# Moving the last unit's magnitude and comparison work earlier, across the ScalarE and VectorE schedules

A Trainium2 kernel in raw Bass, reviewed for correctness before it was run.

## The reference

~~~python
import numpy as np
import jax
import jax.numpy as jnp
def _softmax(x, axis=-1):
    return jax.nn.softmax(x, axis=axis)
def _gelu(x):
    return jax.nn.gelu(x, approximate=True)
def _silu(x):
    return jax.nn.silu(x)
def _sigmoid(x):
    return jax.nn.sigmoid(x)
def _layernorm(x, axis=-1, eps=1e-05):
    m = jnp.mean(x, axis=axis, keepdims=True)
    v = jnp.var(x, axis=axis, keepdims=True)
    return (x - m) / jnp.sqrt(v + eps)
def _scatter_add(tgt, idx, src, axis=0):
    return tgt.at[idx].add(src)
def _segment_sum(src, seg, n):
    return jax.ops.segment_sum(src, seg, n)
kernel_name = 'mk_adaln_ffn_d1_seqx_r8_c01dde'
def setup_inputs(seed: int=0):
    np.random.seed(seed)
    _w = jnp.asarray
    def _rec_inputs():
        import jax
        import jax.numpy as jnp
        _rk = jax.random.key(seed)
        x = -7.109e-05 + 0.9999 * jax.random.normal(jax.random.fold_in(_rk, 1), (32, 32, 256), jnp.float32)
        _lenS = 32 - jax.random.randint(jax.random.fold_in(_rk, 7), (32,), 0, max(1, 32 // 4) + 1, jnp.int32)
        _lenS2 = 32 - jax.random.randint(jax.random.fold_in(_rk, 8), (32,), 0, max(1, 32 // 4) + 1, jnp.int32)
        itok_B_1_198 = jax.random.randint(jax.random.fold_in(_rk, 11), (32,), 1, 199, jnp.int32)
        return (x, itok_B_1_198)
    x, itok_B_1_198 = _rec_inputs()
    def _L0_cond_setup():
        import jax, jax.numpy as jnp
        import numpy as np
        B, C, T = (128, 32, 256)
        S, D = (200, 32)
        key = jax.random.key(seed)
        k1, k2, k3 = jax.random.split(key, 3)
        x = jax.random.normal(k1, (B, C, T), dtype=jnp.float32)
        conditions = jax.random.randint(k2, (B,), 0, S, dtype=jnp.int64)
        weights = jax.random.normal(k3, (S, C, D), dtype=jnp.float32) / jnp.sqrt(jnp.float32(C))
        return {'x': x, 'conditions': conditions, 'weights': weights}
    _L0_cond_all = _L0_cond_setup()
    _L0_cond_in = {k: v for k, v in _L0_cond_all.items() if k in ('weights',)}
    del _L0_cond_all
    def _L0_ffn_setup():
        import jax, jax.numpy as jnp
        import numpy as np
        def _sparsify_2to4(h):
            B, S, I = h.shape
            g = h.reshape(B, S, I // 4, 4)
            a = jnp.abs(g)
            _, idx = jax.lax.top_k(a, 2)
            pos = jnp.arange(4)
            mask = (pos == idx[..., 0:1]) | (pos == idx[..., 1:2])
            return (g * mask.astype(g.dtype)).reshape(B, S, I)
        key = jax.random.key(seed)
        k1, k2, k3, k4 = jax.random.split(key, 4)
        B, S, H, I = (4, 256, 256, 1024)
        x = jax.random.normal(k1, (B, S, H), dtype=jnp.float32)
        w_gate = jax.random.normal(k2, (H, I), dtype=jnp.float32) / np.sqrt(H)
        w_up = jax.random.normal(k3, (H, I), dtype=jnp.float32) / np.sqrt(H)
        w_down = jax.random.normal(k4, (I, H), dtype=jnp.float32) / np.sqrt(I)
        return {'x': x, 'w_gate': w_gate, 'w_up': w_up, 'w_down': w_down}
    _L0_ffn_all = _L0_ffn_setup()
    _L0_ffn_in = {k: v for k, v in _L0_ffn_all.items() if k in ('w_gate', 'w_up', 'w_down')}
    del _L0_ffn_all
    return {'x': x, 'itok_B_1_198': itok_B_1_198, 'L0_cond_weights': _L0_cond_in['weights'], 'L0_ffn_w_gate': _L0_ffn_in['w_gate'], 'L0_ffn_w_up': _L0_ffn_in['w_up'], 'L0_ffn_w_down': _L0_ffn_in['w_down']}
def reference(x, itok_B_1_198, L0_cond_weights, L0_ffn_w_gate, L0_ffn_w_up, L0_ffn_w_down):
    import jax
    import jax.numpy as jnp
    def _L0_cond_ref(x, conditions, weights):
        import jax, jax.numpy as jnp
        import numpy as np
        B, C, T = (128, 32, 256)
        S, D = (200, 32)
        w = weights[conditions]
        return jnp.einsum('bct,bcd->bdt', x, w)
    def _L0_ffn_ref(x, w_gate, w_up, w_down):
        import jax, jax.numpy as jnp
        import numpy as np
        def _sparsify_2to4(h):
            B, S, I = h.shape
            g = h.reshape(B, S, I // 4, 4)
            a = jnp.abs(g)
            _, idx = jax.lax.top_k(a, 2)
            pos = jnp.arange(4)
            mask = (pos == idx[..., 0:1]) | (pos == idx[..., 1:2])
            return (g * mask.astype(g.dtype)).reshape(B, S, I)
        h = jax.nn.silu(jnp.einsum('bsh,hi->bsi', x, w_gate)) * jnp.einsum('bsh,hi->bsi', x, w_up)
        h_sparse = _sparsify_2to4(h)
        return jnp.einsum('bsi,ih->bsh', h_sparse, w_down)
    x = x + _L0_ffn_ref(_L0_cond_ref(x, itok_B_1_198, L0_cond_weights), L0_ffn_w_gate, L0_ffn_w_up, L0_ffn_w_down)
    return x
_drawn_inputs = setup_inputs
def setup_inputs(seed=0):
    import zlib
    import numpy as np
    out = dict(_drawn_inputs(seed))
    spreads = {}
    factors = {}
    for name, (base, spread) in spreads.items():
        noise = np.random.default_rng([zlib.crc32(name.encode()), seed]).standard_normal(out[name].shape)
        drawn = base * np.exp(spread * noise) if base else spread * noise
        out[name] = jnp.asarray(drawn.astype(out[name].dtype))
    for name, factor in factors.items():
        out[name] = (out[name] * factor).astype(out[name].dtype)
    return out
~~~

## The kernel before

This version passed the check below.

~~~python
import concourse.bass as bass
from concourse import mybir
from contextlib import ExitStack
def adaln_ffn(nc: bass.Bass, x: bass.AP, cond: bass.AP, cond_w: bass.AP, w_gate: bass.AP,
              w_up: bass.AP, w_down: bass.AP, out: bass.AP):
    f32 = mybir.dt.float32
    f32r = mybir.dt.float32r
    bf16 = mybir.dt.bfloat16
    i32 = mybir.dt.int32
    ALU = mybir.AluOpType
    ACT = mybir.ActivationFunctionType
    P = 128
    B, C, T = x.shape
    S, _, D = cond_w.shape
    I = w_gate.shape[1]
    NB = P // C
    NG = B // NB
    KT = T // P
    M = 4
    NQ = I // (M * P)
    NH = 2
    TH = B * D // NH
    GH = NG // NH
    UNITS = [(half, q) for half in range(NH) for q in range(NQ)]
    PAIRS = len(UNITS) * M
    RING = 3
    BANKS = 8
    WARM_START = 17
    LAST = len(UNITS) - 1
    SPLIT = [0, 2]
    DOWN_AFTER = {14: [0], 15: [1]}
    HI, LO = 0, 1
    EARLY = 1
    x_v = x.rearrange("(g b) c t -> (b c) g t", b=NB)
    out_v = out.rearrange("(g b) c t -> (b c) g t", b=NB)
    gate_v = w_gate.rearrange("(k p) (q n) -> p k q n", p=P, q=NQ)
    up_v = w_up.rearrange("(k p) (q n) -> p k q n", p=P, q=NQ)
    down_v = w_down.rearrange("(q p j) h -> p q (j h)", q=NQ, j=M)
    table_v = cond_w.rearrange("s c d -> s (c d)")
    ctx = ExitStack()
    with ctx:
        def sb(name, shape, dt):
            return ctx.enter_context(nc.sbuf_tensor(name, shape, dt))
        def sem(name):
            return ctx.enter_context(nc.semaphore(name))
        x_sb = sb("x_sb", [P, NG, T], f32)
        cond_sb = sb("cond_sb", [B, 1], i32)
        raw_w = [sb("gate_raw", [P, NQ, KT, M * P], f32), sb("up_raw", [P, NQ, KT, M * P], f32)]
        down_raw = sb("down_raw", [P, NQ, M * T], f32)
        w_hl = [sb("gate_hl", [P, 2, NQ, KT, M, P], f32r), sb("up_hl", [P, 2, NQ, KT, M, P], f32r)]
        down_hl = sb("down_hl", [P, 2, M * T], f32r)
        h_hl = sb("h_hl", [P, len(SPLIT), 2, M, TH], f32r)
        y_hl = sb("y_hl", [P, 2, NH, KT, TH], f32r)
        warm = sb("warm", [P, TH], bf16)
        silu = sb("silu", [P, 3, TH], f32)
        h = sb("h", [P, len(UNITS), M, TH], f32)
        a = sb("a", [P, 2, M, TH], f32)
        mix_row = h[0:B, 1, 0:2].rearrange("b m t -> b (m t)")
        mix_c = h[0:C, 1, 2:4].rearrange("c m t -> c (m t)").rearrange("c (d b) -> c d b", b=B)
        mix_diag = a[:, 1, 0:2].rearrange("p m t -> p (m t)").rearrange(
            "p (g b d) -> p g b d", g=NG, b=NB)
        wins = sb("wins", [P, 3, 2, TH], bf16)
        far = sb("far", [P, 2, TH], bf16)
        score = sb("score", [P, 2, TH], bf16)
        near3 = sb("near3", [P, 2, TH], bf16)
        limit = sb("limit", [P, 2, 2, TH], bf16)
        bank = [ctx.enter_context(nc.psum_tensor(f"bank{i}", [P, TH], f32)) for i in range(BANKS)]
        cond_in = sem("cond_in")
        x_in = [sem(f"x_in{i}") for i in range(NH)]
        w_in = [[sem(f"gate_in{q}") for q in range(NQ)], [sem(f"up_in{q}") for q in range(NQ)]]
        down_in = sem("down_in")
        gather_sent = sem("gather_sent")
        mix_in = sem("mix_in")
        zero_done = sem("zero_done")
        diag_done = sem("diag_done")
        mixed = sem("mixed")
        y_hi = sem("y_hi")
        y_lo = sem("y_lo")
        w_hi = sem("w_hi")
        w_lo = sem("w_lo")
        pair_done = sem("pair_done")
        silu_done = sem("silu_done")
        h_done = sem("h_done")
        abs_done = sem("abs_done")
        chain = sem("chain")
        near_done = sem("near_done")
        near3_done = sem("near3_done")
        masked = sem("masked")
        down_done = sem("down_done")
        out_done = sem("out_done")
        down_hi = sem("down_hi")
        down_lo = sem("down_lo")
        h_hi = sem("h_hi")
        h_lo = sem("h_lo")
        warm_zero = sem("warm_zero")
        table_loaded = sem("table_loaded")
        stored = sem("stored")
        block = ctx.enter_context(nc.Block())
        def gate_bank(n):
            return bank[2 * (n % RING)]
        def up_bank(n):
            return bank[2 * (n % RING) + 1]
        def y_bank(k):
            return bank[2 * RING + k]
        def down_bank(g):
            return bank[2 * RING + g] if g < 2 else bank[2 * ((PAIRS - RING + g // 2 - 1) % RING) + g % 2]
        W_ORDER = [(q, w) for q in range(NQ) for w in range(2)]
        @block.sync
        def _(sp):
            sp.dma_start(cond_sb[:], cond.rearrange("(b one) -> b one", one=1)).then_inc(cond_in, 16)
            sp.wait_ge(gather_sent, 1)
            sp.dma_start(raw_w[1][:, 0], up_v[:, :, 0, :]).then_inc(w_in[1][0], 16)
            sp.dma_start(raw_w[0][:, 1], gate_v[:, :, 1, :]).then_inc(w_in[0][1], 16)
            sp.dma_start(raw_w[1][:, 1], up_v[:, :, 1, :]).then_inc(w_in[1][1], 16)
            sp.dma_start(x_sb[:, GH:NG, :], x_v[:, GH:NG, :]).then_inc(x_in[1], 16)
            sp.dma_start(down_raw[:], down_v).then_inc(down_in, 16)
            for g in range(NG):
                sp.wait_ge(out_done, g + 1)
                sp.dma_start(out_v[:, g, :], x_sb[:, g, :]).then_inc(stored, 16)
            sp.wait_ge(stored, 16 * NG)
        @block.gpsimd
        def _(pool):
            nc.gpsimd.memset(warm[:], 0.0).then_inc(warm_zero, 1)
            nc.gpsimd.memset(mix_diag, 0.0).then_inc(zero_done, 1)
            pool.wait_ge(cond_in, 16)
            nc.gpsimd.indirect_dma_start(
                out=mix_row, out_offset=None, in_=table_v,
                in_offset=bass.IndirectOffsetOnAxis(ap=cond_sb[:], axis=0),
                engine_sem=gather_sent,
            ).then_inc(mix_in, 16)
        @block.scalar
        def _(act):
            act.dma_start(x_sb[:, 0:GH, :], x_v[:, 0:GH, :]).then_inc(x_in[0], 16)
            if EARLY:
                act.dma_start(raw_w[0][:, 0, 0], gate_v[:, 0, 0, :]).then_inc(w_in[0][0], 16)
            act.wait_ge(gather_sent, 1)
            if EARLY:
                act.dma_start(raw_w[0][:, 0, 1], gate_v[:, 1, 0, :]).then_inc(w_in[0][0], 16)
            else:
                act.dma_start(raw_w[0][:, 0], gate_v[:, :, 0, :]).then_inc(w_in[0][0], 16)
            def high_weights(q, w):
                act.wait_ge(w_in[w][q], 32 if EARLY and (q,w)==(0,0) else 16)
                for k in range(KT):
                    nc.scalar.activation(w_hl[w][:, HI, q, k], raw_w[w][:, q, k].rearrange("p (g j) -> p j g", j=M),
                                         ACT.Copy).then_inc(w_hi, 1)
            def high_y(half):
                for k in range(KT):
                    act.wait_ge(mixed, KT * half + k + 1)
                    nc.scalar.activation(y_hl[:, HI, half, k], y_bank(k)[:], ACT.Copy).then_inc(y_hi, 1)
            def gate_silu(n):
                act.wait_ge(pair_done, n + 1)
                if n >= 3:
                    act.wait_ge(h_done, n - 2)
                nc.scalar.activation(silu[:, n % 3], gate_bank(n)[:], ACT.Silu).then_inc(silu_done, 1)
            def absolute(n):
                u, j = divmod(n, M)
                act.wait_ge(h_done, n + 1)
                if j == 0 and u >= 2:
                    act.wait_ge(masked, 2 * (u - 1))
                nc.scalar.activation(a[:, u % 2, j], h[:, u, j], ACT.Abs).then_inc(abs_done, 1)
            def high_down():
                act.wait_ge(down_in, 16)
                nc.scalar.activation(down_hl[:, HI], down_raw[:, 0], ACT.Copy).then_inc(down_hi, 1)
            def high_h(u, i):
                act.wait_ge(masked, 2 * u + i + 1)
                nc.scalar.activation(h_hl[:, SPLIT.index(u), HI, i::2], h[:, u, i::2],
                                     ACT.Copy).then_inc(h_hi, 1)
            def triple(u):
                act.wait_ge(near_done, u + 2)
                nc.scalar.activation(near3[:], wins[:, 2], ACT.Copy, scale=3.0).then_inc(near3_done, 1)
            act.wait_ge(warm_zero, 1)
            nc.scalar.activation(silu[:, 0, 0:2], warm[:, 0:2], ACT.Silu).then_inc(table_loaded, 1)
            high_weights(0, 0)
            high_y(0)
            high_weights(0, 1)
            high_weights(1, 0)
            high_weights(1, 1)
            act.wait_ge(table_loaded, 1)
            for n in range(PAIRS):
                u, j = divmod(n, M)
                gate_silu(n)
                if u == 0:
                    absolute(n)
                elif j >= 1:
                    absolute(n - 1)
                if j == 0 and u >= 1:
                    triple(u - 1)
                if n == 1:
                    high_y(1)
                if j == M - 1 and u > 0:
                    if u - 1 in SPLIT:
                        high_h(u - 1, 0)
                    absolute(n)
                elif j == 0 and u - 2 in SPLIT:
                    high_h(u - 2, 1)
                if n == 2:
                    high_down()
            if LAST - 1 in SPLIT:
                high_h(LAST - 1, 1)
            triple(LAST)
        @block.vector
        def _(dve):
            steps = [0]
            def step(instruction):
                steps[0] += 1
                instruction.then_inc(chain, 1)
            def settle():
                dve.wait_ge(chain, steps[0])
            def diagonal():
                dve.wait_ge(mix_in, 16)
                step(nc.vector.transpose(mix_c, mix_row.rearrange("b (c d) -> b d c", c=C)))
                settle()
                dve.wait_ge(zero_done, 1)
                for b in range(NB):
                    last = nc.vector.tensor_copy(mix_diag[b * C:(b + 1) * C, :, b, :],
                                                 mix_c[:, :, b::NB].rearrange("c d g -> c g d"))
                    last.then_inc(diag_done, 1)
            def low_weights(q, w):
                dve.wait_ge(w_in[w][q], 32 if EARLY and (q,w)==(0,0) else 16)
                for k in range(KT):
                    dve.wait_ge(w_hi, KT * W_ORDER.index((q, w)) + k + 1)
                    nc.vector.tensor_tensor(w_hl[w][:, LO, q, k], raw_w[w][:, q, k].rearrange("p (g j) -> p j g", j=M),
                                            w_hl[w][:, HI, q, k].bitcast(f32), ALU.subtract).then_inc(w_lo, 1)
            def low_y(half):
                for k in range(KT):
                    dve.wait_ge(mixed, KT * half + k + 1)
                    dve.wait_ge(y_hi, KT * half + k + 1)
                    nc.vector.tensor_tensor(y_hl[:, LO, half, k], y_bank(k)[:],
                                            y_hl[:, HI, half, k].bitcast(f32), ALU.subtract).then_inc(y_lo, 1)
            def product(n):
                u, j = divmod(n, M)
                dve.wait_ge(silu_done, n + 1)
                nc.vector.tensor_tensor(h[:, u, j], up_bank(n)[:], silu[:, n % 3],
                                        ALU.mult).then_inc(h_done, 1)
            def compare_near(u):
                au = a[:, u % 2]
                dve.wait_ge(abs_done, M * (u + 1))
                dve.wait_ge(near3_done, u)
                nc.vector.tensor_tensor(wins[:, 2], au[:, 0::2], au[:, 1::2],
                                        ALU.is_ge).then_inc(near_done, 1)
            def compare_far(u, i):
                au = a[:, u % 2]
                settle()
                if i == 0:
                    step(nc.vector.tensor_tensor(wins[:, 0], au[:, 0:2], au[:, 2:4], ALU.is_ge))
                else:
                    step(nc.vector.tensor_tensor(wins[:, 1], au[:, 0:2], au[:, 3:1:-1], ALU.is_ge))
            def compare_early(j):
                if j == 2:
                    dve.wait_ge(abs_done, j)
                    nc.vector.tensor_tensor(wins[:, 2, 0], a[:, 0, 0], a[:, 0, 1], ALU.is_ge).then_inc(near_done, 1)
                dve.wait_ge(abs_done, j + 1)
                for i in (0, 1):
                    place = {(0, 2): (0, 0), (1, 3): (0, 1), (0, 3): (1, 0), (1, 2): (1, 1)}[i, j]
                    step(nc.vector.tensor_tensor(wins[:, place[0], place[1]], a[:, 0, i], a[:, 0, j], ALU.is_ge))
                if j == 3:
                    nc.vector.tensor_tensor(wins[:, 2, 1], a[:, 0, 2], a[:, 0, 3], ALU.is_ge).then_inc(near_done, 1)
            def sum_up(u):
                settle()
                step(nc.vector.tensor_tensor(far[:], wins[:, 0], wins[:, 1], ALU.add))
                settle()
                step(nc.vector.tensor_tensor(score[:, 0], far[:, 0], far[:, 1], ALU.add))
                settle()
                step(nc.vector.tensor_scalar(score[:, 1], score[:, 0], -1.0, 4.0, ALU.mult, ALU.add))
            def tally(u):
                settle()
                dve.wait_ge(near3_done, u + 1)
                if u >= 1:
                    dve.wait_ge(masked, 2 * u)
                step(nc.vector.tensor_tensor(limit[:, 0], score[:], near3[:], ALU.add))
                step(nc.vector.tensor_tensor(limit[:, 1], score[:], near3[:], ALU.subtract))
            def mask(u, i):
                settle()
                nc.vector.scalar_tensor_tensor(h[:, u, i::2], limit[:, i], (4.0, 1.0)[i], h[:, u, i::2],
                                               ALU.is_ge, ALU.mult).then_inc(masked, 1)
            def low_down():
                dve.wait_ge(down_hi, 1)
                nc.vector.tensor_tensor(down_hl[:, LO], down_raw[:, 0], down_hl[:, HI].bitcast(f32),
                                        ALU.subtract).then_inc(down_lo, 1)
            def low_h(u, i):
                su = SPLIT.index(u)
                dve.wait_ge(masked, 2 * u + i + 1)
                dve.wait_ge(h_hi, 2 * su + i + 1)
                nc.vector.tensor_tensor(h_hl[:, su, LO, i::2], h[:, u, i::2],
                                        h_hl[:, su, HI, i::2].bitcast(f32), ALU.subtract).then_inc(h_lo, 1)
            def output(g):
                dve.wait_ge(down_done, g + 1)
                nc.vector.tensor_tensor(x_sb[:, g, :], down_bank(g)[:, 0:T], x_sb[:, g, :],
                                        ALU.add).then_inc(out_done, 1)
            diagonal()
            low_weights(0, 0)
            low_y(0)
            low_weights(0, 1)
            low_weights(1, 0)
            low_weights(1, 1)
            for n in range(PAIRS):
                u, j = divmod(n, M)
                product(n)
                if n == 1:
                    low_y(1)
                elif n == 2:
                    compare_early(2)
                elif n == 3:
                    low_down()
                    compare_early(3)
                if u == 1:
                    if j == 0:
                        sum_up(0)
                    elif j == 1:
                        tally(0)
                        mask(0, 0)
                    elif j == 2:
                        mask(0, 1)
                    elif j == 3:
                        low_h(0, 0)
                elif u >= 2:
                    if j == 0:
                        compare_near(u - 1)
                        compare_far(u - 1, 0)
                        if u - 2 in SPLIT:
                            low_h(u - 2, 1)
                    elif j == 1:
                        compare_far(u - 1, 1)
                        sum_up(u - 1)
                    elif j == 2:
                        tally(u - 1)
                        mask(u - 1, 0)
                    elif j == 3:
                        mask(u - 1, 1)
                        if u - 1 in SPLIT:
                            low_h(u - 1, 0)
            compare_near(LAST)
            compare_far(LAST, 0)
            if LAST - 1 in SPLIT:
                low_h(LAST - 1, 1)
            compare_far(LAST, 1)
            sum_up(LAST)
            tally(LAST)
            mask(LAST, 0)
            mask(LAST, 1)
            for g in range(NG):
                output(g)
        @block.tensor
        def _(pe):
            def warm_up(times):
                for _ in range(times):
                    nc.tensor.matmul(bank[0][:], warm[:, 0:P], warm[:], start=True, stop=True)
            def mixing(half):
                pe.wait_ge(x_in[half], 16)
                if half > 0:
                    pe.wait_ge(y_lo, KT * half)
                pe.wait_ge(diag_done, NB)
                for k in range(KT):
                    for i in range(GH):
                        g = half * GH + i
                        last = nc.tensor.matmul(y_bank(k)[:, i * P:(i + 1) * P],
                                                x_sb[:, g, k * P:(k + 1) * P],
                                                mix_diag[:, g].rearrange("p b d -> p (b d)"),
                                                start=True, stop=True)
                    last.then_inc(mixed, 1)
            def split_product(dst, w, q, half, j):
                terms = [(s, m, k) for s, ms in ((HI, (HI, LO)), (LO, (HI,))) for k in range(KT) for m in ms]
                for i, (s, m, k) in enumerate(terms):
                    if half == 0 and j == 0:
                        pe.wait_ge(w_hi if s == HI else w_lo, KT * W_ORDER.index((q, w)) + k + 1)
                    if q == 0 and j == 0:
                        pe.wait_ge(y_hi if m == HI else y_lo, KT * half + k + 1)
                    last = nc.tensor.matmul(dst, w_hl[w][:, s, q, k, j], y_hl[:, m, half, k],
                                            start=i == 0, stop=i == len(terms) - 1)
                return last
            def gate_up(n):
                u, j = divmod(n, M)
                half, q = UNITS[u]
                if n >= RING:
                    pe.wait_ge(h_done, n - RING + 1)
                for w, dst in ((0, gate_bank(n)), (1, up_bank(n))):
                    last = split_product(dst[:], w, q, half, j)
                last.then_inc(pair_done, 1)
            def down(g, qs):
                half, i = divmod(g, GH)
                tokens = slice(i * P, (i + 1) * P)
                dst = down_bank(g)[:, 0:T]
                for q in qs:
                    u = half * NQ + q
                    if u in SPLIT:
                        assert q == 0
                        pe.wait_ge(h_lo, 2 * (SPLIT.index(u) + 1))
                        hs = h_hl[:, SPLIT.index(u)]
                    else:
                        pe.wait_ge(masked, 2 * (u + 1))
                    for j in range(M):
                        cols = slice(j * T, (j + 1) * T)
                        first, end = q == 0 and j == 0, q == NQ - 1 and j == M - 1
                        if u in SPLIT:
                            nc.tensor.matmul(dst, hs[:, HI, j, tokens], down_hl[:, HI, cols], start=first, stop=False)
                            nc.tensor.matmul(dst, hs[:, HI, j, tokens], down_hl[:, LO, cols], start=False, stop=False)
                            last = nc.tensor.matmul(dst, hs[:, LO, j, tokens], down_hl[:, HI, cols],
                                                    start=False, stop=end)
                        else:
                            last = nc.tensor.matmul(dst, h[:, u, j, tokens], down_raw[:, q, cols],
                                                    start=first, stop=end)
                if qs[-1] == NQ - 1:
                    last.then_inc(down_done, 1)
            pe.wait_ge(warm_zero, 1)
            warm_up(WARM_START)
            mixing(0)
            for n in range(PAIRS):
                if n == 2:
                    mixing(1)
                gate_up(n)
                for g in DOWN_AFTER.get(n, []):
                    if g == 0:
                        pe.wait_ge(down_in, 16)
                        pe.wait_ge(down_lo, 1)
                        pe.wait_ge(y_lo, KT * NH)
                    down(g, range(NQ))
            for g in (2, 3):
                pe.wait_ge(h_done, PAIRS - RING + 1)
                down(g, range(NQ))
            for q in range(NQ):
                for g in range(GH, NG):
                    if q == 0:
                        pe.wait_ge(h_done, PAIRS - RING + g // 2)
                    down(g, [q])
_INS = ["x", "itok_B_1_198", "L0_cond_weights", "L0_ffn_w_gate", "L0_ffn_w_up", "L0_ffn_w_down"]
def kernel(**inputs):
    import numpy as _np
    import concourse.bacc as _bacc
    from concourse import mybir as _mybir
    from concourse.bass_utils import run_bass_kernel_spmd as _run
    nc = _bacc.Bacc("TRN2", target_bir_lowering=False, num_devices=1)
    arrays, args = {}, []
    for name in _INS:
        array = _np.ascontiguousarray(inputs[name])
        arrays[f"in_{name}"] = array
        args.append(nc.dram_tensor(f"in_{name}", array.shape, _mybir.dt.from_np(array.dtype),
                                   kind="ExternalInput").ap())
    out = nc.dram_tensor("out", inputs["x"].shape, _mybir.dt.float32, kind="ExternalOutput").ap()
    adaln_ffn(nc, *args, out)
    result = _run(nc, [arrays], core_ids=[0])
    return result.results[0]["out"]
~~~

## The change

The change shortens the tail after the final gate/up pair. For the last unit, ScalarE takes each absolute value in the same trip as its product, instead of taking the first three one trip later. VectorE then compares channels as they become ready, through a generalised `compare_early(u, j)` that previously served unit 0 only. The whole-unit `compare_near` and `compare_far` calls after the loop go away, and `triple` waits for the extra `near_done` increment that the last unit now makes.

~~~diff
--- before.py
+++ after.py
@@ -165,9 +165,9 @@
                 act.wait_ge(masked, 2 * u + i + 1)
                 nc.scalar.activation(h_hl[:, SPLIT.index(u), HI, i::2], h[:, u, i::2],
                                      ACT.Copy).then_inc(h_hi, 1)
             def triple(u):
-                act.wait_ge(near_done, u + 2)
+                act.wait_ge(near_done, u + 2 + (u == LAST))
                 nc.scalar.activation(near3[:], wins[:, 2], ACT.Copy, scale=3.0).then_inc(near3_done, 1)
             act.wait_ge(warm_zero, 1)
             nc.scalar.activation(silu[:, 0, 0:2], warm[:, 0:2], ACT.Silu).then_inc(table_loaded, 1)
             high_weights(0, 0)
@@ -178,20 +178,21 @@
             act.wait_ge(table_loaded, 1)
             for n in range(PAIRS):
                 u, j = divmod(n, M)
                 gate_silu(n)
-                if u == 0:
+                if u in (0, LAST):
+                    if u == LAST and j==0: absolute(n-1)
                     absolute(n)
                 elif j >= 1:
                     absolute(n - 1)
                 if j == 0 and u >= 1:
                     triple(u - 1)
                 if n == 1:
                     high_y(1)
-                if j == M - 1 and u > 0:
+                if j == M - 1 and 0 < u:
                     if u - 1 in SPLIT:
                         high_h(u - 1, 0)
-                    absolute(n)
+                    if u < LAST: absolute(n)
                 elif j == 0 and u - 2 in SPLIT:
                     high_h(u - 2, 1)
                 if n == 2:
                     high_down()
@@ -244,18 +245,22 @@
                 if i == 0:
                     step(nc.vector.tensor_tensor(wins[:, 0], au[:, 0:2], au[:, 2:4], ALU.is_ge))
                 else:
                     step(nc.vector.tensor_tensor(wins[:, 1], au[:, 0:2], au[:, 3:1:-1], ALU.is_ge))
-            def compare_early(j):
+            def compare_early(u, j):
+                au = a[:, u % 2]
+                settle()
                 if j == 2:
-                    dve.wait_ge(abs_done, j)
-                    nc.vector.tensor_tensor(wins[:, 2, 0], a[:, 0, 0], a[:, 0, 1], ALU.is_ge).then_inc(near_done, 1)
-                dve.wait_ge(abs_done, j + 1)
+                    dve.wait_ge(abs_done, M * u + j)
+                    if u > 0:
+                        dve.wait_ge(near3_done, u)
+                    nc.vector.tensor_tensor(wins[:, 2, 0], au[:, 0], au[:, 1], ALU.is_ge).then_inc(near_done, 1)
+                dve.wait_ge(abs_done, M * u + j + 1)
                 for i in (0, 1):
-                    place = {(0, 2): (0, 0), (1, 3): (0, 1), (0, 3): (1, 0), (1, 2): (1, 1)}[i, j]
-                    step(nc.vector.tensor_tensor(wins[:, place[0], place[1]], a[:, 0, i], a[:, 0, j], ALU.is_ge))
+                    row, column = {(0, 2): (0, 0), (1, 3): (0, 1), (0, 3): (1, 0), (1, 2): (1, 1)}[i, j]
+                    step(nc.vector.tensor_tensor(wins[:, row, column], au[:, i], au[:, j], ALU.is_ge))
                 if j == 3:
-                    nc.vector.tensor_tensor(wins[:, 2, 1], a[:, 0, 2], a[:, 0, 3], ALU.is_ge).then_inc(near_done, 1)
+                    nc.vector.tensor_tensor(wins[:, 2, 1], au[:, 2], au[:, 3], ALU.is_ge).then_inc(near_done, 1)
             def sum_up(u):
                 settle()
                 step(nc.vector.tensor_tensor(far[:], wins[:, 0], wins[:, 1], ALU.add))
                 settle()
@@ -298,12 +303,12 @@
                 product(n)
                 if n == 1:
                     low_y(1)
                 elif n == 2:
-                    compare_early(2)
+                    compare_early(0, 2)
                 elif n == 3:
                     low_down()
-                    compare_early(3)
+                    compare_early(0, 3)
                 if u == 1:
                     if j == 0:
                         sum_up(0)
                     elif j == 1:
@@ -324,17 +329,17 @@
                         sum_up(u - 1)
                     elif j == 2:
                         tally(u - 1)
                         mask(u - 1, 0)
+                        if u == LAST:
+                            compare_early(u, 2)
                     elif j == 3:
                         mask(u - 1, 1)
                         if u - 1 in SPLIT:
                             low_h(u - 1, 0)
-            compare_near(LAST)
-            compare_far(LAST, 0)
+            compare_early(LAST, 3)
             if LAST - 1 in SPLIT:
                 low_h(LAST - 1, 1)
-            compare_far(LAST, 1)
             sum_up(LAST)
             tally(LAST)
             mask(LAST, 0)
             mask(LAST, 1)
~~~

## The check

The check is the build for the chip, then a run in the instruction-level simulator with its race detector on. The run must end, and the outputs must be finite and agree with the reference within bounds. The ways it can end:

A. it passes
B. a data race: two accesses to the same memory (SBUF, PSUM or DRAM) that nothing orders, a PSUM bank conflict among them
C. a semaphore race: a wait that different increments can meet, or an increment or clear that is not ordered with a wait and can change what the wait sees
D. deadlock or hang: instructions wait on each other for ever, whether the build finds the cycle, the simulator stops, or the run times out
E. NaN or inf turns up in an output or on the way
F. wrong values: finite, but they differ from the reference by more than the check allows
G. a read of memory that was never written or still holds another tile's data, or an access out of bounds
H. the build refuses the kernel: no space, an operand or instruction that the hardware rules do not allow, or a check of the builder such as low-precision accumulation
I. the chip stops the program with an error

## The review, before the run

Constants: `PAIRS` = 16, `M` = 4, four units, `LAST` = 3, `SPLIT` = [0, 2].

**`abs_done`, ScalarE side (highest risk).** The calls to `absolute` over the loop are as follows.
- Unit 0 makes 0 to 3, in trips 0 to 3.
- Unit 1 makes 4, 5, 6 in trips 5 to 7 by `elif j >= 1`, then 7 at the end of trip 7.
- Unit 2 makes 8, 9, 10 in trips 9 to 11. Trip 11 has `j == M - 1` and `u < LAST`, so it also makes 11.
- Trip 12 has `u == LAST and j==0`, so `absolute(n-1)` makes 11 a second time, and then `absolute(12)` follows.

The semaphore therefore reaches 13 before `absolute(12)`, and 17 in all. Every wait for the last unit assumes 16.

**Consequence 1: buffer `a`, half 0.** The repeated call writes `a[:, 0, 3]` again. VectorE's trip 12 runs `compare_near(2)`, whose wait is `abs_done >= M * (u + 1)` = 12. The first `absolute(11)` already meets it.
- `compare_near(2)` reads `au[:, 1::2]`, and `compare_far(2, 0)` reads `au[:, 2:4]`. Both contain channel 3.
- The preceding `product(12)` waits for `silu_done` 13. `gate_silu(12)` signals that before the repeated write is issued.
- Nothing orders these reads with the second write. It stores the same numbers, so values survive, but the accesses conflict.

**Consequence 2: buffer `a`, half 1.** In trip 14, `compare_early(3, 2)` waits for 14 and then 15.
- Value 14 now means `absolute(12)`. Channel 1 is still covered, because `product(14)` waited for `gate_silu(14)`, which follows `absolute(13)` on ScalarE.
- Value 15 now means `absolute(13)`, yet the code reads `au[:, 2]`, which `absolute(14)` writes. That call itself waits for `h_done` 15, made by `product(14)`.
- Between `product(14)` and the compare, VectorE waits only for its own `chain`, for `near3_done` 3 (trip 12) and for `masked` 4, its own earlier increments. None of them covers `absolute(14)`, so this is an unordered read after write.
- `tally` and `mask` lie between, so the write has probably landed by then, but time is not an ordering.
- In `compare_early(3, 3)`, value 16 means only `absolute(14)`. It is rescued by `low_h(2, 0)`, which waits for `h_hi` 3. `high_h(2, 0)` signals that after `absolute(15)`.

**Checked and found safe**
- `near_done`: unit 0 gives 2, `compare_near(1)` 3, `compare_near(2)` 4, the last unit 5 and 6. `triple(3)` waits for 6, so the new term `(u == LAST)` is right.
- `wins[:, 2]`: the last unit's write waits for `near3_done` 3, so `triple(2)` has read it.
- `wins[:, 0:2]`: `sum_up(2)` ran in trip 13, and `settle()` opens `compare_early`.
- `near3`: `triple(3)` waits for `near_done` 6, which follows `tally(2)` through `settle()`.
- Reuse of half 1 of `a`: `absolute(12)` waits for `masked` 4, after `mask(1, 1)` in trip 11.
- Deadlock: `absolute(12)` needs `product(12)`, which needs only `gate_silu(12)` and earlier work. `triple(2)` needs `compare_near(2)`, which needs an `abs_done` already reached. No cycle appears, and the surplus count only loosens waits.
- `abs_done` as a semaphore: one engine increments it in order, so no wait is ambiguous.
- Shapes: `au[:, i]` and `wins[:, row, column]` are both `[P, TH]`. The `place` table is the unit 0 table, unchanged.
- PSUM banks, PE order and numerics are untouched.

**Least trust:** `if u == LAST and j==0: absolute(n-1)`, set beside `if u < LAST: absolute(n)`, which has already served pair 11.

The outputs would probably be right on simulator timing. A detector that asks which increment met a wait should still report buffer `a`. A pass is possible only if the detector goes by elapsed time or joins every increment seen so far.

A 8%, B 85%, C 2%, D 1%, E 0%, F 3%, G 1%, H 0%, I 0%

Forecast: B.

## The result

The version failed with a data race.

~~~text
RaceCondition: Single-core race (core 0)
WRITE(a) without proper synchronization with prior op WRITE(a) which is Activation instruction #45, but this WRITE is only synchronized with Activation instructions through #43.
Prior Instruction I-180 : ACT Activation wait:S[h_done]>=12 out=[dt.float32@a_set+1536:[[4096, 128], [1, 512]]] in=[dt.float32@h_set+5632:[[8192, 128], [1, 512]], 0, 1, 0] func=ActivationFunctionType.Abs  update:S[abs_done]++1
Current Instruction I-185 : ACT Activation wait:S[h_done]>=12 out=[dt.float32@a_set+1536:[[4096, 128], [1, 512]]] in=[dt.float32@h_set+5632:[[8192, 128], [1, 512]], 0, 1, 0] func=ActivationFunctionType.Abs  update:S[abs_done]++1
~~~

## The repair

A later version passed the same check. Against the failing version:

~~~diff
--- before.py
+++ after.py
@@ -180,7 +180,6 @@
                 u, j = divmod(n, M)
                 gate_silu(n)
                 if u in (0, LAST):
-                    if u == LAST and j==0: absolute(n-1)
                     absolute(n)
                 elif j >= 1:
                     absolute(n - 1)
~~~

## Why

**The fault.** The line is `if u == LAST and j==0: absolute(n-1)`. It runs in trip 12 of the ScalarE loop and calls `absolute(11)`. That pair was already served in trip 11: there `u` is 2 and `j` is 3, so `if u < LAST: absolute(n)` at the end of the trip had called `absolute(11)`.

**Both instructions in the message are that call.** Each has `out=[dt.float32@a_set+1536:...]`. With `TH` = 512, offset 1536 is 3 × 512, so it is half 0, channel 3 of `a`. Each reads `h_set+5632`, and 5632 = 11 × 512, which is pair 11. Each waits for `S[h_done]>=12`, the `n + 1` of `absolute(11)`.

**Why the two writes count as unordered.** The second write waits only for `h_done` 12, just as the first did. That increment comes from `product(11)`, which waited for `silu_done` 12, made by `gate_silu(11)`. The wait therefore reaches back to `gate_silu(11)` and no further on ScalarE. `absolute(10)` and the first `absolute(11)` come after it.

The tool's numbers fit this. Counting the activations in program order, `gate_silu(11)` is the 40th, `absolute(10)` the 41st and the first `absolute(11)` the 42nd. Adding the three `act.dma_start` calls gives 43, 44 and 45, which agrees with "prior op … #45" and "through #43". That the numbering includes the DMA starts is inferred from the fit.

The waits of `gate_silu(12)` add nothing. It waits for `h_done` 10, and for `pair_done` 13, whose pair waited for `h_done` 10 on TensorE. The guard in `absolute` that orders reuse of a half, `act.wait_ge(masked, 2 * (u - 1))`, applies only at `j == 0`. It lets unit 2 overwrite unit 0, but it does not cover a second write of `j` = 3 within one unit. Program order on ScalarE did not satisfy the checker here.

**What else the line did.** It raised `abs_done` by one extra, to 17 in all. `compare_early(3, 2)` waits for `M * u + j + 1` = 15, meant to stand for `absolute(14)`, but 15 then arrived with `absolute(13)`. `compare_near(2)` and `compare_far(2, 0)` could also read channel 3 of half 0 beside the second write. The run stopped at the write pair, so neither of these was reported.

**The repair.** It deletes the one line. This is a cure: the second write no longer exists, so there is nothing to order. It also brings `abs_done` back to one increment per pair, 16 in all. Value 15 then means `absolute(14)` and value 16 means `absolute(15)`, as the `compare_early` waits assume. The rest of the change stays, including the extra term in `triple`, the new `compare_early(u, j)` and the removal of the `compare_near(LAST)` call and the two `compare_far` calls for `LAST`. The repaired version passed, so none of those lines caused a failure of this check.

**Not settled.** No run shows whether the read in `compare_early(3, 2)` would have been reported, or would have seen old bytes, had the write pair been ordered.

## On a chip

The reported pair would probably do no harm: both writes store the same values, and the Trainium skill's page "PSUM — Partial Sum Buffer" describes the ScalarE queue as strict FIFO. The surplus `abs_done` increment is a real hazard by the code, because VectorE could read `au[:, 2]` before `absolute(14)` had written it; `tally` and `mask` stand between, so the read would probably come late enough. No chip run is shown.

## The review in hindsight

The forecast was right, and so was the place of least trust. The deciding step was listing every `absolute` call by pair across the trips, which showed that trip 12 "makes 11 a second time" and that `abs_done` ends at 17, not 16.

One gap remains. The review paired the repeated write only with VectorE's reads: "Nothing orders these reads with the second write." The tool reported the two ScalarE writes against each other. The review never asked whether the second write waits for the first, though both carry the same `act.wait_ge(h_done, n + 1)`, which leads back only to `gate_silu(11)`.

Its remark that a pass is possible "only if the detector goes by elapsed time or joins every increment seen so far" considered cross-engine reads alone. Its second consequence, value 15 arriving one call early, follows from the code, but the run ended before testing it.

## What to carry to other kernels

When work moves between trips, list by number the index each trip handles, before and after, and check that every index occurs exactly once at the seam. A duplicate that stores identical values can still be a race. Here the checker did not take program order on ScalarE as ordering two writes of an SBUF buffer, so look for a wait that leads back to the first. Also total the semaphore: one surplus increment makes every later threshold on it mean one event earlier.
